# A change to a kernel

A Trainium2 kernel in Tile for eight cores. Each change is traced through the code before it is run; then its result is given, and at the end why.

## The inputs

From the reference program:

~~~python
kernel_name = 'mk_flamingo_gated_d1_seqx_r8_426a03'
~~~

The reference program's inputs, by name, type and shape, before any split over the cores:

~~~text
x: bfloat16 [8, 128, 128]
ctx_1024: bfloat16 [8, 128, 128]
fside_Bx1xSxS2_0: bfloat16 [8, 1, 128, 128]
g_xattn: bfloat16 [1]
g_ffn: bfloat16 [1]
L0_xattn_Wq: bfloat16 [1024, 128]
L0_xattn_Wk: bfloat16 [1024, 128]
L0_xattn_Wv: bfloat16 [1024, 128]
L0_xattn_Wo: bfloat16 [128, 1024]
L0_ffn_shared_gate: bfloat16 [256, 128]
L0_ffn_shared_up: bfloat16 [256, 128]
L0_ffn_shared_down: bfloat16 [128, 256]
L0_ffn_gate_w: bfloat16 [8, 128, 256]
L0_ffn_up_w: bfloat16 [8, 128, 256]
L0_ffn_down_w: bfloat16 [8, 256, 128]
L0_ffn_router_w: bfloat16 [8, 128]
L0_ffn_routing_bias: bfloat16 [8]
~~~

## The kernel

This version passes the check below.

~~~python
import numpy as np
import concourse.bass as bass
import concourse.tile as tile
from concourse import mybir
F32 = mybir.dt.float32
F16 = mybir.dt.float16
BF = mybir.dt.bfloat16
U32 = mybir.dt.uint32
ACTF = mybir.ActivationFunctionType
ALU = mybir.AluOpType
AX = mybir.AxisListType
ET = mybir.EngineType
_ALL = ("core_a", "core_b", "hbm")
def input_shard_spec():
    return {
        "x": (_ALL, None, None),
        "ctx_1024": (_ALL, None, None),
        "fside_Bx1xSxS2_0": (_ALL, None, None, None),
    }
def kernel(tc, ins, outs):
    nc = tc.nc
    out = outs[0]
    P = 128
    with (
        nc.allow_low_precision(reason="hi/lo split operands"),
        tc.tile_pool(name="c", bufs=1) as cp,
        tc.tile_pool(name="ps", bufs=1, space=bass.MemoryType.PSUM) as pb,
        tc.manual_schedule(engines={ET.PE, ET.DVE, ET.Activation, ET.Pool, ET.SP}),
    ):
        def bank(i, shape, dt=F32, name="b"):
            return pb.tile(shape, dt, name=name, tag=f"b{i}")
        def c(shape, dt, name):
            return cp.tile(shape, dt, name=name, tag=name)
        mm = nc.tensor.matmul
        tr = nc.tensor.transpose
        x_bf = c([P, P], BF, "x_bf")
        ctx_bf = c([P, P], BF, "ctx_bf")
        mask_bf = c([P, P], BF, "mask_bf")
        nc.sync.dma_start(x_bf[:], ins["x"][0])
        nc.scalar.dma_start(ctx_bf[:], ins["ctx_1024"][0])
        wkT = c([P, 1, 1024], BF, "wkT")
        wqT = c([P, 1, 1024], BF, "wqT")
        wvT = c([P, 1, 1024], BF, "wvT")
        woT = c([P, 8, P], BF, "woT")
        nc.sync.dma_start_transpose(wkT[:], ins["L0_xattn_Wk"][:, :])
        nc.sync.dma_start_transpose(wqT[:], ins["L0_xattn_Wq"][:, :])
        nc.sync.dma_start_transpose(wvT[:], ins["L0_xattn_Wv"][:, :])
        nc.sync.dma_start_transpose(woT[:], ins["L0_xattn_Wo"][:, :])
        sgT = c([P, 1, 256], BF, "sgT")
        suT = c([P, 1, 256], BF, "suT")
        sdT = c([P, 2, P], BF, "sdT")
        gw = c([P, 8, 256], BF, "gw")
        uw = c([P, 8, 256], BF, "uw")
        dw = c([P, 8, 2, P], BF, "dw")
        nc.sync.dma_start(gw[:], ins["L0_ffn_gate_w"].rearrange("e h i -> h e i"))
        nc.sync.dma_start_transpose(sgT[:], ins["L0_ffn_shared_gate"][:, :])
        nc.sync.dma_start_transpose(suT[:], ins["L0_ffn_shared_up"][:, :])
        nc.sync.dma_start_transpose(sdT[:], ins["L0_ffn_shared_down"][:, :])
        nc.sync.dma_start(uw[:], ins["L0_ffn_up_w"].rearrange("e h i -> h e i"))
        nc.sync.dma_start(dw[:], ins["L0_ffn_down_w"].rearrange("e (i t) h -> i e t h", t=2))
        rw = c([8, P], BF, "rw")
        gg = c([P, 2], BF, "gg")
        rb = c([P, 8], BF, "rb")
        nc.gpsimd.dma_start(mask_bf[:], ins["fside_Bx1xSxS2_0"][0, 0])
        ones = c([P, P], F32, "ones")
        nc.gpsimd.memset(ones[:], 1.0)
        id32 = c([P, P], F32, "id32")
        nc.gpsimd.affine_select(out=id32[:], in_=ones[:], pattern=[[-1, P]], base=0,
                                channel_multiplier=1, compare_op=ALU.is_equal, fill=0.0)
        idb = c([P, P], BF, "idb")
        nc.gpsimd.tensor_copy(idb[:], id32[:])
        nidb = c([P, P], BF, "nidb")
        nc.gpsimd.tensor_scalar(out=nidb[:], in0=id32[:], scalar1=-1.0, scalar2=None, op0=ALU.mult)
        epst = c([P, 1], F32, "epst")
        nc.gpsimd.memset(epst[:], 1e-5)
        nc.gpsimd.dma_start(rw[:], ins["L0_ffn_router_w"][:, :])
        nc.gpsimd.dma_start(gg[:, 0:1], ins["g_xattn"][:].unsqueeze(0).to_broadcast([P, 1]))
        nc.gpsimd.dma_start(gg[:, 1:2], ins["g_ffn"][:].unsqueeze(0).to_broadcast([P, 1]))
        nc.gpsimd.dma_start(rb[:], ins["L0_ffn_routing_bias"][:].unsqueeze(0).to_broadcast([P, 8]))
        id16 = c([P, P], F16, "id16")
        nc.gpsimd.tensor_copy(id16[:], id32[:])
        one16 = c([P, 1], F16, "one16")
        nc.gpsimd.memset(one16[:], 1.0)
        iota = c([P, 8], F32, "iota")
        for e in range(8):
            nc.gpsimd.memset(iota[:, e:e + 1], float(e))
        cm = c([P, 8], F32, "cm")
        nc.gpsimd.memset(cm[:], float(np.exp(-1.0)))
        wm = c([P, 512], BF, "wm")
        nc.vector.memset(wm[:], 0.0)
        nc.scalar.preload_act_table_set("natural_log_exp_and_others")
        wps = bank(1, [P, 512], name="warm")
        def warm(n, cols=512):
            for _ in range(n):
                mm(wps[:, 0:cols], wm[:, 0:P], wm[:, 0:cols], start=True, stop=True)
        warm(5)
        st1 = c([P, 6], F32, "st1")
        nc.vector.bn_stats(st1[:], x_bf[:])
        mv1 = c([P, 2], F32, "mv1")
        nc.vector.bn_aggr(mv1[:], st1[:])
        lv1 = c([P, 1], F32, "lv1")
        nc.scalar.activation(lv1[:], mv1[:, 1:2], ACTF.Ln, bias=epst[:])
        rs1 = c([P, 1], F32, "rs1")
        nc.scalar.activation(rs1[:], lv1[:], ACTF.Exp, scale=-0.5)
        UP = [2, 4, 0, 6]
        S = {}
        def masks(u):
            for e in range(2):
                S[u, e] = bank(UP[u] + e, [P, 2, P], name="S")
                mm(S[u, e][:], nidb[:], mask_bf[:].unsqueeze(1).to_broadcast([P, 2, P]),
                   start=True, stop=False, skip_group_check=True)
        ctp = bank(6, [P, P], BF, "ctp")
        tr(ctp[:], ctx_bf[:], idb[:])
        ctxT = c([P, P], BF, "ctxT")
        nc.vector.tensor_copy(ctxT[:], ctp[:])
        xn = c([P, P], F32, "xn")
        nc.vector.tensor_scalar(out=xn[:], in0=x_bf[:], scalar1=mv1[:, 0:1], scalar2=rs1[:],
                                op0=ALU.subtract, op1=ALU.mult)
        masks(0)
        masks(1)
        Kf = c([P, 8, P], F32, "Kf")
        Qf = c([P, 8, P], F32, "Qf")
        V = c([P, 1024], F16, "V")
        xtp = bank(7, [P, P], F32, "xtp")
        tr(xtp[:], xn[:], id32[:])
        def proj(b, w, half, rhs):
            ps = bank(b, [P, 4, P], name="pj")
            for i in range(4):
                cc = half * 4 + i
                for j, r in enumerate(rhs):
                    mm(ps[:, i, :], w[:, 0, cc * P:(cc + 1) * P], r, start=(j == 0), stop=(j == len(rhs) - 1))
            return ps
        xh = c([P, P], F16, "xh")
        xl = c([P, P], F16, "xl")
        nc.scalar.copy(xh[:], xtp[:])
        nc.vector.tensor_tensor(out=xl[:], in0=xtp[:], in1=xh[:], op=ALU.subtract)
        kp0 = proj(0, wkT, 0, [ctxT[:]])
        nc.scalar.copy(Kf[:, 0:4, :], kp0[:])
        kp1 = proj(1, wkT, 1, [ctxT[:]])
        nc.vector.tensor_copy(Kf[:, 4:8, :], kp1[:])
        def qproj(q, bk):
            ps = bank(bk, [P, 2, P], name="qp")
            for i in range(2):
                cc = 2 * q + i
                for j, r in enumerate([xh[:], xl[:]]):
                    mm(ps[:, i, :], wqT[:, 0, cc * P:(cc + 1) * P], r, start=(j == 0), stop=(j == 1))
            return ps
        def qcopy_a(q, ps):
            nc.scalar.activation(Qf[:, 2 * q:2 * q + 2, :], ps[:], ACTF.Copy, scale=-1.0)
        q0 = qproj(0, 6)
        q1 = qproj(1, 7)
        q2 = qproj(2, 0)
        qcopy_a(0, q0)
        nc.vector.tensor_scalar(out=Qf[:, 2:4, :], in0=q1[:], scalar1=-1.0, scalar2=None, op0=ALU.mult)
        q3 = qproj(3, 6)
        qcopy_a(2, q2)
        qcopy_a(3, q3)
        def qk(u, lo=0, hi=2):
            for i in range(lo, hi):
                for e in range(2):
                    r = slice(64 * e, 64 * e + 64)
                    mm(S[u, e][:, i, :], Qf[r, 2 * u + i, :], Kf[r, 2 * u + i, :],
                       start=False, stop=False, skip_group_check=True)
        mn = c([P, 4, 2, 2], BF, "mn")
        def rowmin(u):
            for e in range(2):
                nc.vector.tensor_reduce(out=mn[:, u, e, :], in_=S[u, e][:], axis=AX.X, op=ALU.min)
        def submin(u, lo=0, hi=2):
            for e in range(lo, hi):
                mm(S[u, e][:], nidb[:], mn[:, u, e, :].unsqueeze(2).to_broadcast([P, 2, P]),
                   start=False, stop=True, skip_group_check=True)
        E = [c([P, 4, P], F16, f"E{u}") for u in range(4)]
        def expo(u):
            for e in range(2):
                nc.scalar.activation(E[u][:, 2 * e:2 * e + 2, :], S[u, e][:], ACTF.Exp, scale=-1.0)
        V = c([P, 1024], F16, "V")
        def vproj(g, bk):
            ps = bank(bk, [P, 512], name="vp")
            mm(ps[:], ctxT[:], wvT[:, 0, g * 512:(g + 1) * 512], start=True, stop=True)
            return ps
        e2 = c([P, 2], F32, "e2")
        nc.scalar.activation(e2[:], gg[:], ACTF.Exp, scale=2.0)
        nc.gpsimd.tensor_scalar(out=e2[:], in0=e2[:], scalar1=1.0, scalar2=None, op0=ALU.add)
        tg = c([P, 2], F32, "tg")
        qk(0)
        qk(1)
        rst = c([8, 6], F32, "rst")
        nc.vector.bn_stats(rst[:], rw[:])
        rmv = c([8, 2], F32, "rmv")
        nc.vector.bn_aggr(rmv[:], rst[:])
        rwc = c([8, P], F32, "rwc")
        nc.vector.tensor_scalar(out=rwc[:], in0=rw[:], scalar1=rmv[:, 0:1], scalar2=None, op0=ALU.subtract)
        rowmin(0)
        v0 = vproj(0, 7)
        nc.scalar.copy(V[:, 0:512], v0[:])
        masks(2)
        qk(2)
        rowmin(1)
        submin(0)
        expo(0)
        submin(1)
        expo(1)
        masks(3)
        qk(3)
        rowmin(2)
        nc.vector.reciprocal(tg[:], e2[:])
        nc.gpsimd.tensor_scalar(out=tg[:], in0=tg[:], scalar1=-2.0, scalar2=1.0, op0=ALU.mult, op1=ALU.add)
        rowmin(3)
        submin(2)
        expo(2)
        ETs = [c([P, 4, P], F16, f"ET{u}") for u in range(4)]
        TB = [3, 4, 0, 6]
        T = {}
        def etrans(u):
            T[u] = bank(TB[u], [P, 512], name="etp")
            t = T[u][:, 0:256].bitcast(F16).rearrange("p (i q) -> p i q", i=4)
            for i in range(4):
                tr(t[:, i, :], E[u][:, i, :], id16[:])
            return t
        def etcopy(u, t):
            nc.vector.tensor_copy(ETs[u][:], t)
        r2 = [c([P, 2, 2, 2], F16, f"r2{p}") for p in range(2)]
        r16 = [r2[u // 2][:, u % 2] for u in range(4)]
        def ssp(p):
            return T[2 * p + 1][:, 256:264].rearrange("p (u e i) -> p u e i", u=2, e=2)
        def ssv(u):
            return ssp(u // 2)[:, u % 2]
        def sums(u):
            for e in range(2):
                for i in range(2):
                    mm(ssv(u)[:, e, i:i + 1], ETs[u][:, 2 * e + i, :], one16[:], start=True, stop=True)
        def recip(p):
            nc.vector.reciprocal(r2[p][:], ssp(p))
        def rbc(u, R):
            for i in range(2):
                for e in range(2):
                    mm(R[64 * e:64 * e + 64, i, :], r16[u][:, e, i:i + 1].to_broadcast([P, 64]), id16[:],
                       start=True, stop=True)
        def av(u, A):
            for i in range(2):
                for e in range(2):
                    h = 2 * (2 * u + i) + e
                    mm(A[64 * e:64 * e + 64, i, :], V[:, 64 * h:64 * h + 64], ETs[u][:, 2 * e + i, :],
                       start=True, stop=True)
        An = [c([P, 4, P], F16, f"An{p}") for p in range(2)]
        Af = [c([P, 4, P], F32, f"Af{p}") for p in range(2)]
        def acopy(p, A, lo, hi):
            nc.scalar.copy(Af[p][:, lo:hi, :], A)
        def norm(p, R, lo, hi):
            nc.vector.tensor_tensor(out=An[p][:, lo:hi, :], in0=R, in1=Af[p][:, lo:hi, :], op=ALU.mult)
        def yacc(p, lo, hi):
            for i in range(lo, hi):
                mm(y[:], An[p][:, i, :], woT[:, 4 * p + i, :], start=(p == 0 and i == 0), stop=(p == 1 and i == 3))
        mine = c([P, P], BF, "mine")
        every = c([P, 8, P], BF, "every")
        with tc.collective(replica_groups=[list(range(8))], shared_outs=[every[:]], sems=1) as col:
            t0 = etrans(0)
            t1 = etrans(1)
            submin(3)
            expo(3)
            etcopy(0, t0)
            v1 = vproj(1, 2)
            nc.scalar.copy(V[:, 512:1024], v1[:])
            etcopy(1, t1)
            t2 = etrans(2)
            sums(0)
            sums(1)
            t3 = etrans(3)
            etcopy(2, t2)
            recip(0)
            A0 = bank(5, [P, 2, P], name="A0")
            av(0, A0)
            acopy(0, A0[:], 0, 2)
            R0 = bank(3, [P, 2, P], name="R0")
            rbc(0, R0)
            etcopy(3, t3)
            A1 = bank(2, [P, 2, P], name="A1")
            av(1, A1)
            acopy(0, A1[:], 2, 4)
            R1 = bank(4, [P, 2, P], name="R1")
            rbc(1, R1)
            norm(0, R0[:], 0, 2)
            sums(2)
            sums(3)
            A2 = bank(1, [P, 2, P], name="A2")
            av(2, A2)
            acopy(1, A2[:], 0, 2)
            A3 = bank(7, [P, 2, P], name="A3")
            av(3, A3)
            acopy(1, A3[:], 2, 4)
            recip(1)
            norm(0, R1[:], 2, 4)
            R2 = bank(0, [P, 2, P], name="R2")
            rbc(2, R2)
            R3 = bank(6, [P, 2, P], name="R3")
            rbc(3, R3)
            norm(1, R2[:], 0, 2)
            y = bank(5, [P, P], name="y")
            yacc(0, 0, 4)
            norm(1, R3[:], 2, 4)
            yacc(1, 0, 2)
            rwt = bank(2, [P, 8], name="rwt")
            tr(rwt[:], rwc[:], id32[0:8, 0:8])
            rwT = c([P, 8], F32, "rwT")
            nc.scalar.copy(rwT[:], rwt[:])
            yacc(1, 2, 4)
            wps = bank(3, [P, 512], name="warm2")
            warm(3, 256)
            x1 = c([P, P], F32, "x1")
            nc.vector.scalar_tensor_tensor(out=x1[:], in0=y[:], scalar=tg[:, 0:1], in1=x_bf[:],
                                           op0=ALU.mult, op1=ALU.add)
            x1p = bank(0, [P, P], name="x1p")
            tr(x1p[:], x1[:], id32[:])
            st2 = c([P, 6], F32, "st2")
            nc.vector.bn_stats(st2[:], x1[:])
            mv2 = c([P, 2], F32, "mv2")
            nc.vector.bn_aggr(mv2[:], st2[:])
            x1T = c([P, P], F32, "x1T")
            nc.vector.tensor_copy(x1T[:], x1p[:])
            lv2 = c([P, 1], F32, "lv2")
            nc.scalar.activation(lv2[:], mv2[:, 1:2], ACTF.Ln, bias=epst[:])
            rs2 = c([P, 1], F32, "rs2")
            nc.scalar.activation(rs2[:], lv2[:], ACTF.Exp, scale=-0.5)
            nc.scalar.preload_act_table_set("silu_and_others")
            warm(3, 256)
            lg = bank(1, [P, 8], name="lg")
            mm(lg[:], x1T[:], rwT[:], start=True, stop=True)
            warm(2, 256)
            xn2 = c([P, P], F16, "xn2")
            nc.vector.tensor_scalar(out=xn2[:], in0=x1[:], scalar1=mv2[:, 0:1], scalar2=rs2[:],
                                    op0=ALU.subtract, op1=ALU.mult)
            x2p = bank(4, [P, P], F16, "x2p")
            tr(x2p[:], xn2[:], id16[:])
            warm(2, 256)
            l = c([P, 8], F32, "l")
            nc.vector.scalar_tensor_tensor(out=l[:], in0=lg[:], scalar=rs2[:], in1=rb[:],
                                           op0=ALU.mult, op1=ALU.add)
            xT = c([P, P], F16, "xT")
            nc.vector.tensor_copy(xT[:], x2p[:])
            top = c([P, 8], F32, "top")
            idx = c([P, 8], U32, "idx")
            en = c([P, 2], F32, "en")
            nc.vector.max(out=top[:], in_=l[:])
            nc.gpsimd.tensor_tensor(out=en[:], in0=cm[:, 0:2], in1=top[:, 0:2], op=ALU.pow)
            nc.vector.max_index(out=idx[:], in_max=top[:], in_values=l[:])
            nc.gpsimd.tensor_scalar(out=en[:], in0=en[:], scalar1=1e30, scalar2=1.0, op0=ALU.min, op1=ALU.add)
            idf = c([P, 2], F32, "idf")
            nc.vector.tensor_copy(idf[:], idx[:, 0:2])
            den = c([P, 1], F32, "den")
            nc.gpsimd.tensor_tensor(out=den[:], in0=en[:, 0:1], in1=en[:, 1:2], op=ALU.add)
            ma = c([P, 8], F32, "ma")
            mb = c([P, 8], F32, "mb")
            nc.gpsimd.tensor_scalar(out=ma[:], in0=iota[:], scalar1=idf[:, 0:1], scalar2=en[:, 1:2],
                                    op0=ALU.is_equal, op1=ALU.mult)
            nc.gpsimd.tensor_scalar(out=mb[:], in0=iota[:], scalar1=idf[:, 1:2], scalar2=en[:, 0:1],
                                    op0=ALU.is_equal, op1=ALU.mult)
            nc.gpsimd.tensor_tensor(out=ma[:], in0=ma[:], in1=mb[:], op=ALU.add)
            rden = c([P, 1], F32, "rden")
            w = c([P, 8], F32, "w")
            def gmm(bk, ws, q):
                n = len(ws)
                G = bank(bk, [P, n, P], name="G")[:]
                for i in range(n):
                    mm(G[:, i, :], ws[i], xT[:], start=True, stop=True)
                sg = c([P, 4, P], F16, f"sg{q}")
                nc.scalar.activation(sg[:, 0:n, :], G, ACTF.Silu)
                return sg
            def umm(bk, ws):
                U = bank(bk, [P, len(ws), P], name="U")[:]
                for i in range(len(ws)):
                    mm(U[:, i, :], ws[i], xT[:], start=True, stop=True)
                return U
            def act(U, sg, n, q):
                h = c([P, 4, P], F16, f"h{q}")
                nc.vector.tensor_tensor(out=h[:, 0:n, :], in0=U, in1=sg[:, 0:n, :], op=ALU.mult)
                return h
            def es(wt_, q):
                return [wt_[:, 2 * q + a, hb::2] for a in range(2) for hb in range(2)]
            def down(db, q, h):
                D = bank(db, [P, 2, P], name="D")
                for a in range(2):
                    for hb in range(2):
                        mm(D[:, a, :], h[:, 2 * a + hb, :], dw[:, 2 * q + a, hb, :], start=(hb == 0), stop=(hb == 1))
                return D
            def scale(q, D):
                t = c([P, 2, P], F16, f"cb{q}")
                for a in range(2):
                    nc.scalar.activation(t[:, a, :], D[:, a, :], ACTF.Copy, scale=w[:, 2 * q + a:2 * q + a + 1])
                return t
            def combine(q, t):
                for a in range(2):
                    mm(y2[:], id16[:], t[:, a, :], start=False, stop=(q == 2 and a == 1))
            sgs = gmm(3, [sgT[:, 0, 0:128], sgT[:, 0, 128:256]], 4)
            g0 = gmm(5, es(gw, 0), 0)
            Us = umm(2, [suT[:, 0, 0:128], suT[:, 0, 128:256]])
            g1 = gmm(1, es(gw, 1), 1)
            U0 = umm(0, es(uw, 0))
            hs = act(Us, sgs, 2, 4)
            g2 = gmm(4, es(gw, 2), 2)
            U1 = umm(6, es(uw, 1))
            h0 = act(U0, g0, 4, 0)
            nc.vector.reciprocal(rden[:], den[:])
            nc.gpsimd.tensor_scalar(out=w[:], in0=ma[:], scalar1=rden[:], scalar2=None, op0=ALU.mult)
            wt = c([P, 2], F32, "wt")
            nc.gpsimd.tensor_scalar(out=wt[:], in0=w[:, 6:8], scalar1=tg[:, 1:2], scalar2=None, op0=ALU.mult)
            g3 = gmm(5, es(gw, 3), 3)
            U2 = umm(3, es(uw, 2))
            h1 = act(U1, g1, 4, 1)
            D0 = down(0, 0, h0)
            U3 = umm(2, es(uw, 3))
            y2 = bank(7, [P, P], name="y2")
            for hb in range(2):
                mm(y2[:], hs[:, hb, :], sdT[:, hb, :], start=(hb == 0), stop=False)
            s0 = scale(0, D0)
            h2 = act(U2, g2, 4, 2)
            D1 = down(1, 1, h1)
            s1 = scale(1, D1)
            h3 = c([P, 4, P], F16, "h3")
            D3 = [bank(6, [P, P], name="D3a"), bank(0, [P, P], name="D3b")]
            def h3half(a):
                nc.vector.tensor_tensor(out=h3[:, 2 * a:2 * a + 2, :], in0=U3[:, 2 * a:2 * a + 2, :],
                                        in1=g3[:, 2 * a:2 * a + 2, :], op=ALU.mult)
            def d3half(a):
                for hb in range(2):
                    mm(D3[a][:], h3[:, 2 * a + hb, :], dw[:, 6 + a, hb, :], start=(hb == 0), stop=(hb == 1))
            h3half(0)
            D2 = down(4, 2, h2)
            s2 = scale(2, D2)
            d3half(0)
            h3half(1)
            combine(0, s0)
            d3half(1)
            combine(1, s1)
            combine(2, s2)
            acc = c([P, P], F32, "acc")
            nc.vector.scalar_tensor_tensor(out=acc[:], in0=D3[0][:], scalar=wt[:, 0:1], in1=x1[:],
                                           op0=ALU.mult, op1=ALU.add)
            nc.vector.scalar_tensor_tensor(out=acc[:], in0=D3[1][:], scalar=wt[:, 1:2], in1=acc[:],
                                           op0=ALU.mult, op1=ALU.add)
            nc.vector.scalar_tensor_tensor(out=mine[:], in0=y2[:], scalar=tg[:, 1:2], in1=acc[:],
                                           op0=ALU.mult, op1=ALU.add)
            (recv,) = col.sems
            inc = col.remote_dma_broadcast_einops(every[:], mine[:], remote_sem=recv,
                                                  repeat="R (p k) f -> S (R p) k f", sizes={"k": 8})
            col.wait_inc(recv, inc, acquire=[every[:]])
        nc.sync.dma_start(out=out.rearrange("r (p k) f -> (r p) k f", k=8), in_=every[:])
~~~

## The check

Each version is built for the chip and then run in the instruction-level simulator with its race detector on. The run must end, and the outputs must be finite and agree with the reference within bounds. A version can fail by a data race, a semaphore race, a deadlock, NaN or inf, wrong values, a read of memory that it has not written, or a refusal by the build. The simulator fills memory that was never written with NaN and refuses most reads of bytes that still belong to an earlier tile. Tile gives a tile its slot at its first write; tiles of one tag take their slots in the order in which the code first writes them, while other ready work may be reordered; a deadlock over slots is found when the kernel is built.

## Change 1, to the kernel above

~~~diff
--- before.py
+++ after.py
@@ -138,9 +138,9 @@
         nc.scalar.copy(Kf[:, 0:4, :], kp0[:])
         kp1 = proj(1, wkT, 1, [ctxT[:]])
         nc.vector.tensor_copy(Kf[:, 4:8, :], kp1[:])
-        def qproj(q, bk):
-            ps = bank(bk, [P, 2, P], name="qp")
-            for i in range(2):
+        def qproj(q, bk, n=2):
+            ps = bank(bk, [P, n, P], name="qp")
+            for i in range(n):
                 cc = 2 * q + i
                 for j, r in enumerate([xh[:], xl[:]]):
                     mm(ps[:, i, :], wqT[:, 0, cc * P:(cc + 1) * P], r, start=(j == 0), stop=(j == 1))
@@ -149,12 +149,10 @@
             nc.scalar.activation(Qf[:, 2 * q:2 * q + 2, :], ps[:], ACTF.Copy, scale=-1.0)
         q0 = qproj(0, 6)
         q1 = qproj(1, 7)
-        q2 = qproj(2, 0)
+        q2 = qproj(2, 0, 4)
         qcopy_a(0, q0)
         nc.vector.tensor_scalar(out=Qf[:, 2:4, :], in0=q1[:], scalar1=-1.0, scalar2=None, op0=ALU.mult)
-        q3 = qproj(3, 6)
-        qcopy_a(2, q2)
-        qcopy_a(3, q3)
+        nc.scalar.activation(Qf[:, 4:8, :], q2[:], ACTF.Copy, scale=-1.0)
         def qk(u, lo=0, hi=2):
             for i in range(lo, hi):
                 for e in range(2):
@@ -188,9 +186,6 @@
         nc.vector.bn_stats(rst[:], rw[:])
         rmv = c([8, 2], F32, "rmv")
         nc.vector.bn_aggr(rmv[:], rst[:])
-        rwc = c([8, P], F32, "rwc")
-        nc.vector.tensor_scalar(out=rwc[:], in0=rw[:], scalar1=rmv[:, 0:1], scalar2=None, op0=ALU.subtract)
-        rowmin(0)
         v0 = vproj(0, 7)
         nc.scalar.copy(V[:, 0:512], v0[:])
         masks(2)
@@ -203,6 +198,9 @@
         masks(3)
         qk(3)
         rowmin(2)
+        rwc = c([8, P], F32, "rwc")
+        nc.vector.tensor_scalar(out=rwc[:], in0=rw[:], scalar1=rmv[:, 0:1], scalar2=None, op0=ALU.subtract)
+        rowmin(0)
         nc.vector.reciprocal(tg[:], e2[:])
         nc.gpsimd.tensor_scalar(out=tg[:], in0=tg[:], scalar1=-2.0, scalar2=1.0, op0=ALU.mult, op1=ALU.add)
         rowmin(3)
@@ -271,20 +269,20 @@
             A0 = bank(5, [P, 2, P], name="A0")
             av(0, A0)
             acopy(0, A0[:], 0, 2)
+            A1 = bank(2, [P, 2, P], name="A1")
+            av(1, A1)
             R0 = bank(3, [P, 2, P], name="R0")
             rbc(0, R0)
             etcopy(3, t3)
-            A1 = bank(2, [P, 2, P], name="A1")
-            av(1, A1)
             acopy(0, A1[:], 2, 4)
             R1 = bank(4, [P, 2, P], name="R1")
             rbc(1, R1)
             norm(0, R0[:], 0, 2)
-            sums(2)
-            sums(3)
             A2 = bank(1, [P, 2, P], name="A2")
             av(2, A2)
             acopy(1, A2[:], 0, 2)
+            sums(2)
+            sums(3)
             A3 = bank(7, [P, 2, P], name="A3")
             av(3, A3)
             acopy(1, A3[:], 2, 4)
~~~

### Trace

1. The hunks, in order.
 - `qproj` gains `n`, giving tile `[P, n, P]` and a loop `range(n)`.
 - `q2 = qproj(2, 0, 4)` uses bank 0. q3 in bank 6 and two ACT copies go, and one ACT activation writes `Qf[:, 4:8, :]`.
 - The `rwc` computation and `rowmin(0)` (DVE; S[0,e] in banks 2 and 3; `mn[:, 0]`) leave the place before `v0`.
 - Both reappear after `rowmin(2)`.
 - A1 (bank 2, `av(1)`) moves before R0 (bank 3). `sums(2)` and `sums(3)` (T[3], bank 6) move after A2 (bank 1).

2. Size and indices of q2. The tile takes 4 × 128 × 4 = 2048 bytes per partition, exactly one bank. i=0 gives cc=4, i=1 gives 5, and i=3 gives 7, columns 896:1024 of wqT, in bounds. Each slice is a closed pair: j=0 starts, j=1 stops. Does the start for i=1 harm slice 0? It clears the written bits of the bank and leaves the data, as the Trainium skill's PSUM page states. Slice 0 receives no further accumulation, so it keeps its sum.

3. Coverage of Qf. `qcopy_a(0, q0)` writes 0:2, the DVE op writes 2:4 with -1, and the new activation writes 4:8 with scale -1. Both sides of that activation are `[P, 4, P]`, and ACT may read PSUM. `qk(2)` reads 4 and 5, `qk(3)` reads 6 and 7: all written earlier in the code.

4. Bank order. Bank 0: kp0, q2, S[2,0]. kp0's reader `nc.scalar.copy(Kf[:, 0:4, :], kp0[:])` precedes q2, and q2's reader precedes `masks(2)`. Bank 6: ctp, q0, S[3,0]; q0 is read before `masks(3)`. Neither tag has a cycle.

5. The moved `rwc`. Its inputs `rw` and `rmv` are written before the new place, and its first reader is `tr(rwt[:], rwc[:], ...)` far below. This closes.

6. The moved `rowmin(0)`. Who writes `mn[:, 0, e, :]` before `submin(0)`? The new order is: `qk(0)`, `qk(1)`, bn_stats/bn_aggr, v0, its copy, `masks(2)`, `qk(2)`, `rowmin(1)`, `submin(0)`, `expo(0)`, `submin(1)`, `expo(1)`, `masks(3)`, `qk(3)`, `rowmin(2)`, rwc, `rowmin(0)`. `rowmin(1)` writes only `mn[:, 1, ...]`. `submin(0)` reads `mn[:, 0, e, :].unsqueeze(2)` for e=0 and e=1, elements 0:4 of each partition. The only writer of those elements is `rowmin(0)`, which now comes later in the code.

7. Could the scheduler restore the order? Dependencies come from access history in program order, so a read ahead of a write becomes a write-after-read edge: `rowmin(0)` waits for `submin(0)`. Besides, `tc.manual_schedule` lists both PE and DVE. The read therefore comes first on every schedule.

8. What do those bytes hold? `mn` has its own tag and name in pool "c" with bufs=1; no memset touches it. Index 0 is unwritten and holds the simulator's NaN fill. The read itself is of memory never written. If it were let through, `nidb` times NaN would go into S[0,e], through `expo(0)` into E[0], then ETs[0], y and the output.

9. Other consequences of the move. `rowmin(0)` reads banks 2 and 3 after submin and expo; S[0,0] still owns bank 2 until v1, and S[0,1] owns bank 3 until T[0]. Its release is ordered before both, so no ownership fault. `mn[:, 0]` has no later reader. `rowmin(1)` precedes `submin(1)`, and `rowmin(2)` and `rowmin(3)` precede `submin(2)`.

10. A1 before R0. Bank 2 held v1, read by `nc.scalar.copy(V[:, 512:1024], v1[:])` earlier. `av(1)` covers heads 4 to 7, V columns 256:512, written from v0, and needs ETs[1], copied earlier. R0 needs `recip(0)`, already issued, and bank 3 after T[0] was last read by `etcopy(0)`. No wait points backward.

11. The sums after A2. `sums(2)` and `sums(3)` read ETs[2] and ETs[3], copied before. They write T[3] columns 256:264 in bank 6, and `recip(1)` still follows them. Bank 6 stays with T[3] until R3. `av(2)` needs V 512:768 and ETs[2], both ready; bank 1 was S[2,1], read last by `expo(2)`. This closes.

12. Weighing. The q2 merge and the reorderings in the collective block hold. The read of `mn[:, 0]` in `submin(0)` before any write is certain on every schedule and comes early. It is likely reported as an uninitialised read; the NaN it carries is the next possible label.

Verdict before the run: it reads memory that it has not written, or goes out of bounds (chance of passing: 2 in 100).

### Result

The version read memory that it had not written, or went out of bounds.

~~~text
concourse.bass_interp.WorkerFailure: Worker process crashed during simulation: 1 (exit code 1), 2 (exit code 1), 3 (exit code 1), 4 (exit code 1), 5 (exit code 1), 6 (exit code 1), 7 (exit code 1), 8 (exit code 1)
Worker 1 raised RuntimeError: Attempt to read data for sbuf tensor mn_234 (id: 42) accessed memory that's uninitialized
(The other workers' errors are in this exception's `raised`, and on stderr.)
~~~

## Trying a fix

Steps 6 and 8 found it: worker 1's uninitialised sbuf tensor `mn_234` (id 42) is `mn`, read by `submin(0)` before `rowmin(0)`. The repair must write `mn[:, 0]` first; beside `rowmin(1)` is the latest existing DVE group, and `rwc` keeps its new place.

~~~diff
--- before.py
+++ after.py
@@ -191,4 +191,5 @@
         masks(2)
         qk(2)
+        rowmin(0)
         rowmin(1)
         submin(0)
@@ -201,5 +202,4 @@
         rwc = c([8, P], F32, "rwc")
         nc.vector.tensor_scalar(out=rwc[:], in0=rw[:], scalar1=rmv[:, 0:1], scalar2=None, op0=ALU.subtract)
-        rowmin(0)
         nc.vector.reciprocal(tg[:], e2[:])
         nc.gpsimd.tensor_scalar(out=tg[:], in0=tg[:], scalar1=-2.0, scalar2=1.0, op0=ALU.mult, op1=ALU.add)
~~~

`rowmin(0)` reads the finished scores of `qk(0)` and fills `mn[:, 0]` for both e before `submin(0)`. On the DVE it waits only for `qk(0)`, so no cycle over banks 2 and 3 arises. A second fault could hide in the merged q2 or in the moved A1 and sums, but their readers follow their writers and each bank's earlier tile is read before its reuse. That risk is small. Chance of passing: 95 in 100.

The patched version passed the check.

The run confirms that writing `mn[:, 0]` before `submin(0)` removes the fault and that nothing hidden behind it fails the check; the patched version was not run on a chip. The patch cures the fault. It gives up the deferral of `rowmin(0)`: the DVE queue has it directly before `rowmin(1)`, as before the change. Directly after `nc.vector.bn_aggr(rmv[:], rst[:])`, or directly before `submin(0)`, would serve as well.

## Why change 1 failed

The rule that decides comes from the check's text: a read of memory that the version has not written fails it. Before the change, `rowmin(0)` stood ahead of `v0`, so the read in `submin(0)` had its producer earlier in the code and waited for it.

A chip has no such refusal, and PE would consume whatever bytes lie there. The value is one shift per row and head, which the softmax normalisation would cancel if finite and moderate. Leftover bytes carry no such promise: NaN, or a shift that takes `Exp` out of F16 range, spoils head outputs. So a chip run is exposed too (not run).

The trace in hindsight. The forecast before the first run was right. Steps 6 to 8 decided it and hold. The result settles what step 12 left open, whether the read or its NaN is reported first: the read. The patched version passed with the merged q2, the later `rwc` and the reordered A1 and `sums` calls still in place, which agrees with steps 2 to 5, 10 and 11 for the simulator.

To carry over. When a change moves a helper call such as `rowmin(u)` down past other calls, look for the first reader of exactly the index it writes, since a neighbouring call on the same tile may write a different slice, and Tile keeps a read that is written first ahead of the later write.
